# A change to a kernel

A Trainium2 kernel in raw Bass. Each change is traced through the code before it is run; then its result is given, and at the end why.

## The inputs

From the reference program:

~~~python
kernel_name = 'mk_dlrm_tower_d1_rec_r8_c2f529'
~~~

The reference program's inputs, by name, type and shape:

~~~text
dense_ctx: float32 [512, 16]
ids: int32 [512, 39]
tbl_0: float32 [12500, 32]
tbl_1: float32 [12500, 32]
tbl_2: float32 [12500, 32]
tbl_3: float32 [1000, 32]
tbl_4: float32 [1250, 32]
tbl_5: float32 [1000, 32]
tbl_6: float32 [125000, 32]
tbl_7: float32 [1000, 32]
tbl_8: float32 [12500, 32]
tbl_9: float32 [12500, 32]
tbl_10: float32 [125000, 32]
tbl_11: float32 [1000, 32]
tbl_12: float32 [125000, 32]
tbl_13: float32 [12500, 32]
tbl_14: float32 [125000, 32]
tbl_15: float32 [12500, 32]
tbl_16: float32 [12500, 32]
tbl_17: float32 [125000, 32]
tbl_18: float32 [1250, 32]
tbl_19: float32 [1250, 32]
tbl_20: float32 [12500, 32]
tbl_21: float32 [125000, 32]
tbl_22: float32 [1000, 32]
tbl_23: float32 [1000, 32]
tbl_24: float32 [1250, 32]
tbl_25: float32 [1250, 32]
tbl_26: float32 [12500, 32]
tbl_27: float32 [1250, 32]
tbl_28: float32 [1000, 32]
tbl_29: float32 [1250, 32]
tbl_30: float32 [1250, 32]
tbl_31: float32 [1000, 32]
tbl_32: float32 [12500, 32]
tbl_33: float32 [12500, 32]
tbl_34: float32 [12500, 32]
tbl_35: float32 [1000, 32]
tbl_36: float32 [1250, 32]
tbl_37: float32 [1000, 32]
tbl_38: float32 [12500, 32]
W_top1: float32 [416, 512]
b_top1: float32 [512]
W_top2: float32 [512, 256]
b_top2: float32 [256]
W_top3: float32 [256, 1]
L0_rec_W0: float32 [1521, 200]
L0_rec_W1: float32 [3900, 200]
L0_rec_W2: float32 [3900, 200]
L0_rec_b0: float32 [200]
L0_rec_b1: float32 [200]
L0_rec_b2: float32 [200]
~~~

## The kernel

This version passes the check below. Lines that stand in the diff are not repeated here, as marked.

~~~python
from contextlib import ExitStack
import concourse.bass as bass
from concourse import mybir
F32 = mybir.dt.float32
F32R = mybir.dt.float32r
I32 = mybir.dt.int32
U32 = mybir.dt.uint32
ALU = mybir.AluOpType
ACT = mybir.ActivationFunctionType
AX = mybir.AxisListType
BATCH, FIELDS, DIM = 512, 39, 32
HIDDEN, MIX = 100, 200
CONTEXT, TOP1, TOP2 = 16, 512, 256
P = 128
GROUPS, FIELD_TILES = 5, 8
LANES, HIDDEN_TILES = 25, 4
ROWS = GROUPS * LANES
CHUNK_BATCH = 8
CHUNK = CHUNK_BATCH * DIM
CHUNKS = BATCH // CHUNK_BATCH
BLOCKS = CHUNK // P
GATHERS = 3
GATHER = FIELDS * CHUNK_BATCH // GATHERS
assert GATHER * GATHERS == FIELDS * CHUNK_BATCH and GATHER <= P
UNIT = 4
UNITS_OF_LAYER = [FIELD_TILES // UNIT, FIELD_TILES * HIDDEN_TILES // UNIT, FIELD_TILES * HIDDEN_TILES // UNIT]
UNITS_PER_STEP = sum(UNITS_OF_LAYER)
PASSES_PER_STEP = 3
WHOLE = {1: 3}
# ... lines 30 to 36 stand in the diff
NUMBER = {p: n for n, p in enumerate(ORDER)}
IS_WHOLE = [WHOLE.get(layer) == n for layer, _ in ORDER for n in range(UNITS_OF_LAYER[layer])]
FIRST_UNIT = {p: sum(UNITS_OF_LAYER[q[0]] for q in ORDER[:n]) for n, p in enumerate(ORDER)}
LOOP_FIRST = 3
class Pass:
    def __init__(self, layer, chunk, like=None):
        self.layer, self.chunk = layer, chunk
# ... lines 44 to 50 stand in the diff
            return NUMBER[layer, self.chunk - back]
        return self.chunk * PASSES_PER_STEP + (NUMBER[layer, self.like - back] - self.like * PASSES_PER_STEP)
    def unit(self, n=0):
        first = FIRST_UNIT[self.layer, self.like] + n
        return first if self.fixed else self.chunk * UNITS_PER_STEP + (first - self.like * UNITS_PER_STEP)
    def whole(self, n):
        return WHOLE.get(self.layer) == n
    def split(self, n, fixed=False):
        first = IS_WHOLE[:FIRST_UNIT[self.layer, self.like] + n].count(False)
        return first if self.fixed or fixed else self.chunk * SPLIT_PER_STEP + (first - self.like * SPLIT_PER_STEP)
    def slot(self, n):
        return self.split(n, fixed=True) % SLOTS
    def before_in_slot(self, n):
        unit = FIRST_UNIT[self.layer, self.like] + n
        same = [u for u in range(unit) if IS_WHOLE[u] == self.whole(n)]
        places = 1 if self.whole(n) else SLOTS
# ... lines 67 to 96 stand in the diff
            like = LOOP_FIRST + s
            run(Segment(step_passes(c + s, like), step_passes(c + s - 1, like - 1), Pass(1, c + s + 1, like + 1)))
    last = CHUNKS - 1
    run(Segment([Pass(1, last), Pass(2, last - 1), Pass(2, last)], step_passes(last - 1, last - 1)))
def pair_runs():
    runs = []
    for g in range(GROUPS):
        for lane in range(3 * FIELD_TILES):
            field = FIELD_TILES * ((g + lane // FIELD_TILES) % GROUPS) + lane % FIELD_TILES
            p = g * LANES + lane
            if field >= FIELDS:
                continue
            if runs and runs[-1][0] + runs[-1][2] == p and runs[-1][1] + runs[-1][2] == field:
                runs[-1][2] += 1
            else:
# ... lines 112 to 132 stand in the diff
        def sb(stack, name, shape, dt=F32):
            return stack.enter_context(nc.sbuf_tensor(name, shape, dt))
        def sem(name):
            return whole.enter_context(nc.semaphore(name))
        x_rows = nc.dram_tensor("x_rows", (CHUNKS, FIELDS, CHUNK), F32, kind="Internal").ap()
        w = [sb(whole, f"w{layer}_split", [P, (UNITS_OF_LAYER[layer] - (layer in WHOLE)) * UNIT, 2, MIX], F32R)
             for layer in range(3)]
        w_whole = sb(whole, "w_whole", [P, len(WHOLE), UNIT, MIX])
        mixed = sb(whole, "mixed", [P, 4, BATCH])
        sums = sb(whole, "sums", [P, 4, CHUNK_BATCH])
        hidden_bias = sb(whole, "hidden_bias", [P, 2, HIDDEN_TILES])
        direct_bias = sb(whole, "direct_bias", [P, 4])
        top1_bias = sb(whole, "top1_bias", [P, TOP1 // P])
        top2_bias = sb(whole, "top2_bias", [P, TOP2 // P])
        ident = sb(whole, "ident", [P, P])
        all_ids = sb(whole, "all_ids", [P, CHUNKS, GATHERS], I32)
        first_rows = sb(whole, "first_rows", [P, GATHERS], I32)
        rows_now = sb(whole, "rows_now", [P, GATHERS], I32)
        gathered = sb(whole, "gathered", [P, GATHERS, DIM])
        with ExitStack() as main:
            fields = [None] * SLOTS
            fields[1] = sb(main, "fields1", [P, FIELD_TILES, CHUNK])
            hidden1 = sb(main, "hidden1", [P, HIDDEN_TILES, CHUNK])
            fields[0] = sb(main, "fields0", [P, FIELD_TILES, CHUNK])
            pair = sb(main, "pair", [P, CHUNK])
            z = [sb(main, f"z{n}", [P, UNIT, CHUNK]) for n in range(SLOTS)]
            z_hi = [sb(main, f"z_hi{n}", [P, UNIT, CHUNK], F32R) for n in range(SLOTS)]
            z_lo = [sb(main, f"z_lo{n}", [P, UNIT, CHUNK], F32R) for n in range(SLOTS)]
            z_whole = sb(main, "z_whole", [P, UNIT, CHUNK])
            cross = sb(main, "cross", [P, BLOCKS, MIX])
            total = sb(main, "total", [P, BLOCKS, MIX])
# ... lines 164 to 170 stand in the diff
        top1 = sb(closing, "top1", [P, 4, TOP1])
        top1_context = sb(closing, "top1_context", [P, TOP1])
        context = sb(closing, "context", [P, BATCH])
        top2 = sb(closing, "top2", [P, TOP1 // P, TOP2])
        top3 = sb(closing, "top3", [P, TOP2 // P])
        t1 = sb(closing, "t1", [P, TOP1 // P, BATCH])
        t2 = sb(closing, "t2", [P, TOP2 // P, BATCH])
# ... lines 178 to 184 stand in the diff
        w_lo_made = sem("w_lo_made")
        small_loaded = sem("small_loaded")
        ids_loaded = sem("ids_loaded")
        padding_zero = sem("padding_zero")
        rows_made = sem("rows_made")
        rows_gathered = sem("rows_gathered")
        rows_stored = sem("rows_stored")
        fields_loaded = sem("fields_loaded")
        pair_loaded = sem("pair_loaded")
        products_made = sem("products_made")
        hi_made = sem("hi_made")
        lo_made = sem("lo_made")
        units_mixed = sem("units_mixed")
        cross_copied = sem("cross_copied")
        totals_made = sem("totals_made")
        totals_spread = sem("totals_spread")
        passes_turned = sem("passes_turned")
# ... lines 202 to 208 stand in the diff
        waits_passed = {"sp": sem("sp_waits_passed"), "pool": sem("pool_waits_passed")}
        block = whole.enter_context(nc.Block())
        def wait_alone(engine, name, semaphore, count):
            engine.wait_ge(semaphore, count)
# ... lines 213 to 222 stand in the diff
                wait_alone(sp, "sp", rows_stored, c * 16 + 16)
                for g in range(GROUPS):
                    n = min(FIELD_TILES, FIELDS - FIELD_TILES * g)
                    rows = x_rows[bass.ds(c, 1), FIELD_TILES * g:FIELD_TILES * g + n, :]
                    sp.dma_start(fields[like % SLOTS][LANES * g:LANES * (g + 1), 0:n, :],
                                 rows.to_broadcast([LANES, n, CHUNK])).then_inc(fields_loaded, 16)
                for p, f, n in PAIR_RUNS:
                    sp.dma_start(pair[p:p + n, :],
                                 x_rows[bass.ds(c, 1), f:f + n, :].rearrange("c f s -> (c f) s")
                                 ).then_inc(pair_loaded, 16)
            def store_sums(p):
# ... lines 234 to 262 stand in the diff
                        last_user = Pass(0, 1) if p.fixed and p.chunk == 1 else Pass(2, p.chunk - 2, p.like - 2)
                        wait_alone(sp, "sp", products_made, last_user.unit(last_user.units))
# ... lines 265 to 276 stand in the diff
            sp.dma_start(out, y_row[0:1, :]).then_inc(y_stored, 16)
            sp.wait_ge(y_stored, 16)
        @block.gpsimd
        def _(pool):
            pool.wait_ge(ids_loaded, 32)
            with pool.Fori(0, CHUNKS) as c:
                pool.tensor_tensor(rows_now[0:GATHER, :],
                                   all_ids[0:GATHER, bass.ds(c, 1), :].rearrange("p c q -> p (c q)"),
                                   first_rows[0:GATHER, :], ALU.add).then_inc(rows_made, 1)
                wait_alone(pool, "pool", rows_made, c + 1)
                for q in range(GATHERS):
                    pool.indirect_dma_start(
                        out=gathered[0:GATHER, q, :], out_offset=None, in_=table,
                        in_offset=bass.IndirectOffsetOnAxis(ap=rows_now[0:GATHER, q:q + 1].bitcast(U32), axis=0),
                    ).then_inc(rows_gathered, 16)
                wait_alone(pool, "pool", rows_gathered, c * (16 * GATHERS) + 16 * GATHERS)
                pool.dma_start(x_rows[bass.ds(c, 1), :, :].rearrange("c f (b d) -> (c f b) d", d=DIM)
                               .rearrange("(q p) d -> p q d", p=GATHER),
                               gathered[0:GATHER]).then_inc(rows_stored, 16)
                wait_alone(pool, "pool", rows_stored, c * 16 + 16)
        @block.scalar
        def _(act):
            act.dma_start(all_ids[0:GATHER], ids).then_inc(ids_loaded, 16)
# ... lines 300 to 312 stand in the diff
                if p.before_in_slot(n) is not None:
                    act.wait_ge(units_mixed, p.before_in_slot(n))
                act.activation(z_hi[p.slot(n)][0:ROWS], z[p.slot(n)][0:ROWS], ACT.Copy).then_inc(hi_made, 1)
            def copy_cross(p):
                act.wait_ge(units_mixed, p.unit(p.units))
                act.activation(cross[:], mix[p.bank][:, :, MIX:2 * MIX], ACT.Copy).then_inc(cross_copied, 1)
            def spread_total(p):
                act.wait_ge(totals_made, p.number() + 1)
                for b in range(BLOCKS):
                    lanes = total[:, b, 0:HIDDEN].rearrange("p (j l) -> p j l", j=HIDDEN_TILES).unsqueeze(2)
                    last = act.activation(spread[:, b].rearrange("p j (g l) -> p j g l", g=GROUPS),
                                          lanes.to_broadcast([P, HIDDEN_TILES, GROUPS, LANES]), ACT.Copy)
                last.then_inc(totals_spread, 1)
# ... lines 326 to 334 stand in the diff
                turned = turned_direct(p)
                for half, k in enumerate(range(rows.start, rows.stop)):
                    last = act.activation(turned[:, half], turned[:, half], ACT.Relu,
# ... lines 338 to 344 stand in the diff
                        copy_cross(ended[ADD])
                    if SPREAD in ended and ended[SPREAD].layer < 2:
# ... lines 347 to 387 stand in the diff
                    if n == 0:
                        dve.wait_ge(pair_loaded, p.chunk * (16 * len(PAIR_RUNS)) + 16 * len(PAIR_RUNS))
                        dve.wait_ge(fields_loaded, p.chunk * (16 * GROUPS) + 16 * GROUPS)
                    other = pair[0:ROWS, :]
# ... lines 392 to 398 stand in the diff
                elif not p.fixed or p.split(n) >= SLOTS:
                    dve.wait_ge(lo_made, p.split(n) + 1 - SLOTS)
                place = z_whole if p.whole(n) else z[p.slot(n)]
                dve.tensor_tensor(place[0:ROWS], fields[p.like % SLOTS][0:ROWS, i:i + UNIT, :],
                                  other.unsqueeze(1).to_broadcast([ROWS, UNIT, CHUNK]),
                                  ALU.mult).then_inc(products_made, 1)
            def make_lo(p, n):
                dve.wait_ge(hi_made, p.split(n) + 1)
                if p.before_in_slot(n) is not None:
                    dve.wait_ge(units_mixed, p.before_in_slot(n))
                dve.tensor_tensor(z_lo[p.slot(n)][0:ROWS], z[p.slot(n)][0:ROWS],
                                  z_hi[p.slot(n)][0:ROWS].bitcast(F32), ALU.subtract).then_inc(lo_made, 1)
            def add_cross(p):
                dve.wait_ge(cross_copied, p.number() + 1)
                if not p.fixed or p.number() > 0:
                    dve.wait_ge(passes_turned, p.number())
                dve.tensor_tensor(total[:], mix[p.bank][:, :, 0:MIX], cross[:], ALU.add).then_inc(totals_made, 1)
            def sum_columns(p):
                dve.wait_ge(passes_activated, p.number() + 1)
                if not p.fixed or p.chunk > 0:
                    dve.wait_ge(sums_stored[p.layer], p.chunk * 16)
                dve.tensor_reduce(sums[0:HIDDEN, direct_rows(p.layer), :],
                                  turned_direct(p).rearrange("p h (b d) -> p h b d", d=DIM),
                                  AX.X, ALU.add).then_inc(passes_summed, 1)
# ... lines 423 to 429 stand in the diff
                        add_cross(ended[ADD])
                    if SUM in ended:
# ... lines 432 to 454 stand in the diff
                        pe.wait_ge(whole_loaded, 16 * len(WHOLE))
                    for k in range(UNIT):
                        for b in range(BLOCKS):
                            mm = pe.matmul(mix[p.bank][:, b, 0:MIX], z_whole[0:ROWS, k, P * b:P * (b + 1)],
                                           w_whole[0:ROWS, list(WHOLE).index(p.layer), k, :], start=False,
# ... lines 460 to 473 stand in the diff
                mm.then_inc(units_mixed, 1)
            def hidden_passes(p):
                before = sum(q[0] < 2 for q in ORDER[:NUMBER[p.layer, p.like]])
                return before if p.fixed else p.chunk * 2 + (before - 2 * p.like)
            def turn(p):
                if p.layer < 2:
# ... lines 480 to 485 stand in the diff
                            at = CHUNK * (j % 2) + P * b
                            pe.transpose(mix[p.bank][0:ROWS, j // 2, at:at + P], spread[:, b, j, :], ident[:])
                    halves = range(2) if p.layer == 2 else (1,)
                    for h, half in enumerate(halves):
                        last = pe.transpose(turned_direct(p)[:, h, P * b:P * (b + 1)],
# ... lines 491 to 524 stand in the diff
    def given(name):
        return np.asarray(inputs[name])
    tables = [given(f"tbl_{f}") for f in range(FIELDS)]
    starts = np.cumsum([0] + [t.shape[0] for t in tables[:-1]]).astype(np.int32)
    by_row = np.repeat(starts, CHUNK_BATCH).reshape(GATHERS, GATHER)
    by_chunk = given("ids").reshape(CHUNKS, CHUNK_BATCH, FIELDS).transpose(0, 2, 1).reshape(CHUNKS, GATHERS, GATHER)
    arrays = {
        "table": np.concatenate(tables),
        "dense_t": np.ascontiguousarray(given("dense_ctx").T),
        "ids": np.ascontiguousarray(by_chunk.transpose(2, 0, 1)),
        "table_start": np.ascontiguousarray(by_row.T),
# ... lines 536 to 542 stand in the diff
        for turn in range(3):
            other = (g + turn) % GROUPS
# ... lines 545 to 560 stand in the diff
    arrays["bias_direct"] = np.ascontiguousarray(
        np.stack([biases[0][HIDDEN:], biases[1][HIDDEN:], biases[2][:HIDDEN], biases[2][HIDDEN:]], axis=1))
    arrays["w_top1"] = given("W_top1")
    arrays["b_top1"] = np.ascontiguousarray(given("b_top1").reshape(TOP1 // P, P).T)
    arrays["w_top2"] = given("W_top2")
    arrays["b_top2"] = np.ascontiguousarray(given("b_top2").reshape(TOP2 // P, P).T)
    arrays["w_top3"] = np.ascontiguousarray(given("W_top3").reshape(TOP2 // P, P).T)
    return arrays
def kernel(**inputs):
    import concourse.bacc as bacc
    from concourse.bass_utils import run_bass_kernel_spmd
    nc = bacc.Bacc("TRN2", target_bir_lowering=False, num_devices=1)
    arrays = lay_out(inputs)
    aps = {name: nc.dram_tensor(name, a.shape, mybir.dt.from_np(a.dtype), kind="ExternalInput").ap()
           for name, a in arrays.items()}
    out = nc.dram_tensor("out", (BATCH, 1), F32, kind="ExternalOutput").ap()
    tower(nc, out=out.rearrange("b one -> one b"), **aps)
    result = run_bass_kernel_spmd(nc, [arrays], core_ids=[0])
    return result.results[0]["out"]
~~~

## The check

Each version is built for the chip and then run in the instruction-level simulator with its race detector on. The run must end, and the outputs must be finite and agree with the reference within bounds. A version can fail by a data race, a semaphore race, a deadlock, NaN or inf, wrong values, a read of memory that it has not written, or a refusal by the build. The simulator fills memory that was never written with NaN and refuses most reads of bytes that still belong to an earlier tile.

## Change 1, to the kernel above

~~~diff
--- before.py
+++ after.py
@@ -30,7 +30,7 @@
 SPLIT_PER_STEP = UNITS_PER_STEP - len(WHOLE)
 SLOTS = 3
 ADD, SPREAD, TURN, ACTIVATE, SUM = SLOTS, SLOTS + 1, 3, SLOTS + 3, SLOTS + 4
-ORDER = [(0, 0), (1, 0), (0, 1)]
+ORDER = [(0, 0), (0, 1), (1, 0)]
 for _c in range(1, CHUNKS - 1):
     ORDER += [(1, _c), (0, _c + 1), (2, _c - 1)]
 ORDER += [(1, CHUNKS - 1), (2, CHUNKS - 2), (2, CHUNKS - 1)]
@@ -44,7 +44,7 @@
         self.fixed = isinstance(chunk, int)
         self.like = chunk if self.fixed else like
         self.units = UNITS_OF_LAYER[layer]
-        self.bank = 0 if self.fixed and (layer, chunk) == ORDER[-1] else layer
+        self.bank = {(0, 1): 2, ORDER[-1]: 0}.get((layer, chunk) if self.fixed else None, layer)
     def number(self, layer=None, back=0):
         layer = self.layer if layer is None else layer
         if self.fixed:
@@ -67,30 +67,35 @@
         return None if len(same) < places else self.unit(n) + (same[-places] + 1 - unit)
 def step_passes(c, like):
     return [Pass(1, c, like), Pass(0, c + 1, like + 1), Pass(2, c - 1, like - 1)]
+class Idle:
+    def __init__(self, units):
+        self.units = units
 class Segment:
-    def __init__(self, passes, behind=(), ahead=None, fresh=False, weights=range(0)):
-        self.passes, self.behind, self.ahead = passes, list(behind), ahead
-        self.fresh, self.weights = fresh, weights
+    def __init__(self, passes, behind=(), ahead=None, fresh=False, pieces=None):
+        self.steps = passes
+        self.passes, self.behind, self.ahead = [p for p in passes if isinstance(p, Pass)], list(behind), ahead
+        self.fresh, self.pieces = fresh, pieces or {}
     def timeline(self):
-        units = [(p, n) for p in self.passes for n in range(p.units)]
+        units = [(p if isinstance(p, Pass) else None, n) for p in self.steps for n in range(p.units)]
         ends, at = {}, 0
         for p in reversed(self.behind):
             at -= p.units
             ends[at + p.units - 1] = p
         at = 0
-        for p in self.passes:
+        for p in self.steps:
             at += p.units
-            ends[at - 1] = p
+            if isinstance(p, Pass):
+                ends[at - 1] = p
         following = units[1:] + [(self.ahead, 0) if self.ahead else (None, 0)]
         steps = [(p, n, q, m) for (p, n), (q, m) in zip(units, following)]
         if not self.ahead:
             steps += [(None, 0, None, 0)] * SUM
         for k, (p, n, q, m) in enumerate(steps):
-            yield p, n, q, m, {k - e: done for e, done in ends.items() if k > e}
+            yield p, n, q, m, {k - e: done for e, done in ends.items() if k > e}, self.pieces.get(k, ())
 def run_segments(engine, run):
-    run(Segment([Pass(0, 0)], fresh=True, weights=PIECES_1))
-    run(Segment([Pass(1, 0), Pass(0, 1)], fresh=True, weights=PIECES_2))
-    run(Segment(step_passes(1, 1), (), Pass(1, 2), fresh=True))
+    opening = [Pass(0, 0), Pass(0, 1), Idle(ACTIVATE - UNITS_OF_LAYER[0] - 1), Pass(1, 0)]
+    run(Segment(opening, (), Pass(1, 1), fresh=True, pieces=PIECES_AFTER))
+    run(Segment(step_passes(1, 1), opening[:2] + opening[3:], Pass(1, 2)))
     run(Segment(step_passes(2, 2), step_passes(1, 1), Pass(1, 3)))
     with engine.Fori(LOOP_FIRST, CHUNKS - 1 - (SLOTS - 1), SLOTS) as c:
         for s in range(SLOTS):
@@ -112,21 +117,14 @@
                 runs.append([p, field, 1])
     return runs
 PAIR_RUNS = pair_runs()
-PIECES = [(0, 0)] + [(layer, j) for layer in (1, 2) for j in range(HIDDEN_TILES)]
-PIECES_1 = range(1, 1 + HIDDEN_TILES)
-PIECES_2 = range(1 + HIDDEN_TILES, 1 + 2 * HIDDEN_TILES)
-def raw_place(n):
-    return (0, 1) if n == 0 else ((n - 1) % 2, 2 + (n - 1) // 2)
-def piece_tiles(n):
-    layer, j = PIECES[n]
-    whole_tile = WHOLE[layer] * UNIT if layer in WHOLE else None
-    first = FIELD_TILES * j
-    if whole_tile is None or first + FIELD_TILES <= whole_tile:
-        return slice(0, FIELD_TILES), slice(first, first + FIELD_TILES)
-    if first < whole_tile:
-        return slice(0, whole_tile - first), slice(first, whole_tile)
-    return slice(0, FIELD_TILES), slice(first - UNIT, first - UNIT + FIELD_TILES)
-assert FIELD_TILES == 2 * UNIT and 0 not in WHOLE and all(n % 2 for n in WHOLE.values())
+PIECES = [(layer, n) for layer in range(3) for n in range(UNITS_OF_LAYER[layer]) if WHOLE.get(layer) != n]
+RAWS = 3
+PIECES_BEFORE = range(0, 8)
+PIECES_AFTER = {1: range(8, 11), 4: range(11, 12), 5: range(12, 13), 6: range(13, 14), 8: range(14, 15),
+                9: range(15, 16), 10: range(16, len(PIECES))}
+def split_places(layer, n):
+    first = UNIT * (n - (n > WHOLE.get(layer, n)))
+    return slice(first, first + UNIT)
 def tower(nc, table, dense_t, ids, table_start, identity, w0, w0_mirror, w1, w2, bias_hidden, bias_direct,
           w_top1, b_top1, w_top2, b_top2, w_top3, out):
     with ExitStack() as whole:
@@ -164,7 +162,8 @@
             spread = sb(main, "spread", [P, BLOCKS, HIDDEN_TILES, ROWS])
             hidden2 = [sb(main, "hidden2_0", [P, HIDDEN_TILES, CHUNK])]
             with ExitStack() as opening:
-                raw = [sb(opening, f"raw{n}", [P, FIELD_TILES, MIX]) for n in range(2)]
+                raw = [sb(opening, f"raw{n}", [P, UNIT, MIX]) for n in range(RAWS)]
+            mirror = [z[n + 1][:, :, 0:MIX] for n in range(UNITS_OF_LAYER[0])]
             fields[2] = sb(main, "fields2", [P, FIELD_TILES, CHUNK])
             hidden2 += [sb(main, f"hidden2_{n}", [P, HIDDEN_TILES, CHUNK]) for n in (1, 2)]
         closing = whole.enter_context(ExitStack())
@@ -178,7 +177,8 @@
         y_row = sb(closing, "y_row", [P, BATCH])
         mix = [whole.enter_context(nc.psum_tensor(f"mix{n}", [P, BLOCKS, 2 * CHUNK], F32)) for n in range(3)]
         direct = [whole.enter_context(nc.psum_tensor(f"direct{n}", [P, 2 * CHUNK], F32)) for n in range(2)]
-        raw_loaded = [sem(f"raw_loaded{n}") for n in range(2)]
+        raw_loaded = [sem(f"raw_loaded{n}") for n in range(RAWS)]
+        mirror_loaded = sem("mirror_loaded")
         w0_folded = sem("w0_folded")
         whole_loaded = sem("whole_loaded")
         w_hi_made = sem("w_hi_made")
@@ -202,7 +202,7 @@
         passes_activated = sem("passes_activated")
         passes_summed = sem("passes_summed")
         sums_stored = [sem(f"sums_stored{n}") for n in range(3)]
-        top_loaded = sem("top_loaded")
+        top1_loaded, top23_loaded = sem("top1_loaded"), sem("top23_loaded")
         t1_mixed, t1_made = sem("t1_mixed"), sem("t1_made")
         t2_mixed, t2_made = sem("t2_mixed"), sem("t2_made")
         y_mixed, y_made, y_stored = sem("y_mixed"), sem("y_made"), sem("y_stored")
@@ -213,10 +213,16 @@
             engine.sem_inc(waits_passed[name], 1)
         def direct_rows(layer):
             return slice(2, 4) if layer == 2 else slice(layer, layer + 1)
+        def hidden_of(p):
+            if p.layer == 1:
+                return hidden2[p.like % SLOTS]
+            return hidden2[2] if p.fixed and p.chunk == 0 else hidden1
         def turned_direct(p):
             if p.layer == 2:
                 return mix[p.bank][0:HIDDEN, 0, :].rearrange("p (h s) -> p h s", h=2)
             return direct[p.layer][0:HIDDEN, 0:CHUNK].unsqueeze(1)
+        def t1_bank(m):
+            return mix[1 + m // 2][:, m % 2]
         @block.sync
         def _(sp):
             def load_fields(c, like):
@@ -234,29 +240,31 @@
                 wait_alone(sp, "sp", passes_summed, p.number() + 1)
                 sp.dma_start(mixed[0:HIDDEN, direct_rows(p.layer), bass.ds(p.chunk * CHUNK_BATCH, CHUNK_BATCH)],
                              sums[0:HIDDEN, direct_rows(p.layer), :]).then_inc(sums_stored[p.layer], 16)
-            sp.dma_start(raw[0][0:ROWS], w0[:, 0]).then_inc(raw_loaded[0], 16)
-            sp.dma_start(raw[1][0:ROWS], w0_mirror[:, 0]).then_inc(raw_loaded[1], 16)
+            def load_raw(n):
+                layer, unit = PIECES[n]
+                if n >= RAWS:
+                    sp.wait_ge(w_lo_made, n + 1 - RAWS)
+                sp.dma_start(raw[n % RAWS][0:ROWS], (w0, w1, w2)[layer][:, unit]).then_inc(raw_loaded[n % RAWS], 16)
+            for n in range(UNITS_OF_LAYER[0]):
+                load_raw(n)
+                sp.dma_start(mirror[n][0:ROWS], w0_mirror[:, n]).then_inc(mirror_loaded, 16)
+            load_raw(2)
             for k, layer in enumerate(WHOLE):
-                j, half = divmod(WHOLE[layer], 2)
-                source = (w1, w2)[layer - 1]
-                sp.dma_start(w_whole[0:ROWS, k], source[:, j, UNIT * half:UNIT * (half + 1)]
-                             ).then_inc(whole_loaded, 16)
+                sp.dma_start(w_whole[0:ROWS, k], (w0, w1, w2)[layer][:, WHOLE[layer]]).then_inc(whole_loaded, 16)
             for tile, source in [(hidden_bias[0:ROWS], bias_hidden), (direct_bias[0:HIDDEN], bias_direct),
                                  (top1_bias[:], b_top1), (top2_bias[:], b_top2)]:
                 sp.dma_start(tile, source).then_inc(small_loaded, 16)
             sp.dma_start(ident[:], identity).then_inc(small_loaded, 16)
+            for n in PIECES_BEFORE[3:]:
+                load_raw(n)
             sp.wait_ge(padding_zero, 3)
             load_fields(0, 0)
-            def load_raw(n):
-                layer, j = PIECES[n]
-                sp.wait_ge(w_lo_made, max(n - 1, 1))
-                tiles, _ = piece_tiles(n)
-                sp.dma_start(raw[raw_place(n)[0]][0:ROWS, tiles], (w1, w2)[layer - 1][:, j, tiles]
-                             ).then_inc(raw_loaded[raw_place(n)[0]], 16)
-            for n in PIECES_1:
+            for n in range(PIECES_BEFORE.stop, PIECES_BEFORE.stop + 6):
                 load_raw(n)
             sp.wait_ge(products_made, UNITS_OF_LAYER[0])
             load_fields(1, 1)
+            for n in range(PIECES_BEFORE.stop + 6, len(PIECES)):
+                load_raw(n)
             def run(segment):
                 for p in segment.passes:
                     if p.layer == 1 and (not p.fixed or 0 < p.chunk < CHUNKS - 1):
@@ -265,12 +273,13 @@
                         load_fields(p.chunk + 1, p.like + 1)
                 for p in segment.behind[-1:] + (segment.passes[:-1] if segment.ahead else segment.passes):
                     store_sums(p)
-                if segment.weights == PIECES_1:
-                    load_raw(PIECES_2[0])
-                    load_raw(PIECES_2[1])
-                if segment.weights == PIECES_2:
-                    load_raw(PIECES_2[2])
-                    load_raw(PIECES_2[3])
+                    if segment.ahead is None and p.layer == 1:
+                        sp.wait_ge(products_made, p.unit(p.units))
+                        sp.dma_start(top1[0:HIDDEN], w_top1[0:4 * HIDDEN, :].rearrange("(k p) n -> p k n", p=HIDDEN)
+                                     ).then_inc(top1_loaded, 16)
+                        sp.dma_start(top1_context[0:CONTEXT], w_top1[4 * HIDDEN:, :]).then_inc(top1_loaded, 16)
+                        sp.dma_start(context[0:CONTEXT], dense_t).then_inc(top1_loaded, 16)
+                if segment.pieces:
                     sp.wait_ge(padding_zero, 4)
             run_segments(sp, run)
             sp.wait_ge(y_made, 1)
@@ -300,13 +309,12 @@
             act.dma_start(first_rows[0:GATHER], table_start).then_inc(ids_loaded, 16)
             def split_weights(pieces):
                 for n in pieces:
-                    buffer, loads = raw_place(n)
-                    tiles, places = piece_tiles(n)
-                    if n == 0:
-                        act.wait_ge(w0_folded, 1)
+                    layer, unit = PIECES[n]
+                    if layer == 0:
+                        act.wait_ge(w0_folded, n + 1)
                     else:
-                        act.wait_ge(raw_loaded[buffer], 16 * loads)
-                    act.activation(w[PIECES[n][0]][0:ROWS, places, 0, :], raw[buffer][0:ROWS, tiles], ACT.Copy
+                        act.wait_ge(raw_loaded[n % RAWS], 16 * (n // RAWS) + 16)
+                    act.activation(w[layer][0:ROWS, split_places(layer, unit), 0, :], raw[n % RAWS][0:ROWS], ACT.Copy
                                    ).then_inc(w_hi_made, 1)
             def make_hi(p, n):
                 act.wait_ge(products_made, p.unit(n) + 1)
@@ -326,9 +334,8 @@
             def activate(p):
                 act.wait_ge(passes_turned, p.number() + 1)
                 if p.layer < 2:
-                    tiles = hidden1 if p.layer == 0 else hidden2[p.like % SLOTS]
                     for j in range(HIDDEN_TILES):
-                        act.activation(tiles[0:ROWS, j, :],
+                        act.activation(hidden_of(p)[0:ROWS, j, :],
                                        mix[p.bank][0:ROWS, j // 2, CHUNK * (j % 2):CHUNK * (j % 2 + 1)], ACT.Relu,
                                        bias=hidden_bias[0:ROWS, p.layer, j:j + 1])
                 rows = direct_rows(p.layer)
@@ -338,7 +345,7 @@
                                           bias=direct_bias[0:HIDDEN, k:k + 1])
                 last.then_inc(passes_activated, 1)
             def run(segment):
-                for p, n, _, _, ended in segment.timeline():
+                for p, n, _, _, ended, pieces in segment.timeline():
                     if ACTIVATE in ended:
                         activate(ended[ACTIVATE])
                     if ADD in ended:
@@ -347,41 +354,41 @@
                         spread_total(ended[SPREAD])
                     if p and not p.whole(n):
                         make_hi(p, n)
-                split_weights(segment.weights)
-            split_weights(range(1))
+                    split_weights(pieces)
+            split_weights(PIECES_BEFORE)
             act.wait_ge(small_loaded, 16 * 5)
             run_segments(act, run)
             act.wait_ge(products_made, CHUNKS * UNITS_PER_STEP)
-            act.dma_start(top1[0:HIDDEN], w_top1[0:4 * HIDDEN, :].rearrange("(k p) n -> p k n", p=HIDDEN)
-                          ).then_inc(top_loaded, 16)
-            act.dma_start(top1_context[0:CONTEXT], w_top1[4 * HIDDEN:, :]).then_inc(top_loaded, 16)
-            act.dma_start(context[0:CONTEXT], dense_t).then_inc(top_loaded, 16)
-            act.dma_start(top2[:], w_top2.rearrange("(k p) n -> p k n", p=P)).then_inc(top_loaded, 16)
-            act.dma_start(top3[:], w_top3).then_inc(top_loaded, 16)
+            act.dma_start(top2[:], w_top2.rearrange("(k p) n -> p k n", p=P)).then_inc(top23_loaded, 16)
+            act.dma_start(top3[:], w_top3).then_inc(top23_loaded, 16)
             for m in range(TOP1 // P):
                 act.wait_ge(t1_mixed, m + 1)
-                act.activation(t1[:, m], mix[m // 2][:, m % 2], ACT.Relu, bias=top1_bias[:, m:m + 1]).then_inc(t1_made, 1)
+                act.activation(t1[:, m], t1_bank(m), ACT.Relu, bias=top1_bias[:, m:m + 1]).then_inc(t1_made, 1)
             for m in range(TOP2 // P):
                 act.wait_ge(t2_mixed, m + 1)
-                act.activation(t2[:, m], mix[2][:, m], ACT.Relu, bias=top2_bias[:, m:m + 1]).then_inc(t2_made, 1)
+                act.activation(t2[:, m], direct[m][:], ACT.Relu, bias=top2_bias[:, m:m + 1]).then_inc(t2_made, 1)
             act.wait_ge(y_mixed, 1)
-            act.activation(y_row[0:1, :], direct[0][0:1, :], ACT.Copy).then_inc(y_made, 1)
+            act.activation(y_row[0:1, :], mix[0][0:1, 0, :], ACT.Copy).then_inc(y_made, 1)
         @block.vector
         def _(dve):
             first_row = (FIELDS // FIELD_TILES) * LANES // 32 * 32
             dve.memset(pair[:], 0.0).then_inc(padding_zero, 1)
             for n in range(2):
                 dve.memset(fields[n][first_row:P, FIELD_TILES - 1, :], 0.0).then_inc(padding_zero, 1)
-            dve.wait_ge(raw_loaded[0], 16)
-            dve.wait_ge(raw_loaded[1], 16)
-            dve.tensor_tensor(raw[0][0:ROWS], raw[0][0:ROWS], raw[1][0:ROWS], ALU.add).then_inc(w0_folded, 1)
+            for n in range(UNITS_OF_LAYER[0]):
+                dve.wait_ge(raw_loaded[n], 16)
+                dve.wait_ge(mirror_loaded, 16 * UNITS_OF_LAYER[0])
+                dve.tensor_tensor(raw[n][0:ROWS], raw[n][0:ROWS], mirror[n][0:ROWS], ALU.add).then_inc(w0_folded, 1)
             def split_weights(pieces):
                 for n in pieces:
-                    split = w[PIECES[n][0]]
-                    tiles, places = piece_tiles(n)
+                    layer, unit = PIECES[n]
+                    split = w[layer][0:ROWS, split_places(layer, unit)]
                     dve.wait_ge(w_hi_made, n + 1)
-                    dve.tensor_tensor(split[0:ROWS, places, 1, :], raw[raw_place(n)[0]][0:ROWS, tiles],
-                                      split[0:ROWS, places, 0, :].bitcast(F32), ALU.subtract).then_inc(w_lo_made, 1)
+                    dve.tensor_tensor(split[:, :, 1, :], raw[n % RAWS][0:ROWS], split[:, :, 0, :].bitcast(F32),
+                                      ALU.subtract).then_inc(w_lo_made, 1)
+                    if n == len(PIECES) - 1:
+                        dve.wait_ge(w_lo_made, len(PIECES))
+                        dve.memset(fields[2][first_row:P, FIELD_TILES - 1, :], 0.0).then_inc(padding_zero, 1)
             def make_products(p, n):
                 j, i = divmod(n * UNIT, FIELD_TILES)
                 if p.layer == 0:
@@ -392,7 +399,7 @@
                 else:
                     if n == 0:
                         dve.wait_ge(passes_activated, p.number(p.layer - 1) + 1)
-                    other = (hidden1 if p.layer == 1 else hidden2[p.like % SLOTS])[0:ROWS, j, :]
+                    other = hidden_of(Pass(p.layer - 1, p.chunk, p.like))[0:ROWS, j, :]
                 if p.whole(n):
                     if p.before_in_slot(n) is not None:
                         dve.wait_ge(units_mixed, p.before_in_slot(n))
@@ -423,7 +430,7 @@
             def run(segment):
                 if segment.fresh:
                     make_products(segment.passes[0], 0)
-                for p, n, q, m, ended in segment.timeline():
+                for p, n, q, m, ended, pieces in segment.timeline():
                     if q:
                         make_products(q, m)
                     if ADD in ended:
@@ -432,23 +439,19 @@
                         sum_columns(ended[SUM])
                     if p and not p.whole(n):
                         make_lo(p, n)
-                split_weights(segment.weights)
-                if segment.weights == PIECES_2:
-                    dve.wait_ge(w_lo_made, len(PIECES))
-                    dve.memset(fields[2][first_row:P, FIELD_TILES - 1, :], 0.0).then_inc(padding_zero, 1)
-            split_weights(range(1))
+                    split_weights(pieces)
+            split_weights(PIECES_BEFORE)
             run_segments(dve, run)
         @block.tensor
         def _(pe):
             def mix_unit(p, n):
-                if n == 0:
-                    if p.fixed:
-                        pe.wait_ge(w_lo_made, 1 if p.layer == 0 else len(PIECES) if p.layer == 2 else 2)
-                    if not p.fixed or p.chunk > 0:
-                        banks_last = p.number(back=1) if p.bank == p.layer else p.number(layer=p.bank)
-                        pe.wait_ge(passes_summed, banks_last + 1)
-                if p.fixed and (p.layer, p.chunk) == (1, 0) and n % 2 == 0:
-                    pe.wait_ge(w_lo_made, 2 + n // 2)
+                if n == 0 and p.layer == 2 and p.fixed and p.chunk == 0:
+                    pe.wait_ge(passes_summed, NUMBER[0, 1] + 1)
+                elif n == 0 and not (p.fixed and (p.layer, p.chunk) in ORDER[:3]):
+                    banks_last = p.number(back=1) if p.bank == p.layer else p.number(layer=p.bank)
+                    pe.wait_ge(passes_summed, banks_last + 1)
+                if p.fixed and p.chunk == 0 and not p.whole(n):
+                    pe.wait_ge(w_lo_made, PIECES.index((p.layer, n)) + 1)
                 if p.whole(n):
                     pe.wait_ge(products_made, p.unit(n) + 1)
                     if p.fixed:
@@ -460,14 +463,14 @@
                                            stop=(n == p.units - 1 and k == UNIT - 1), skip_group_check=True)
                     mm.then_inc(units_mixed, 1)
                     return
-                first = n * UNIT - (UNIT if n > WHOLE.get(p.layer, n) else 0)
+                weights = w[p.layer][0:ROWS, split_places(p.layer, n)]
                 for made, part, columns in ((hi_made, z_hi, 2), (lo_made, z_lo, 1)):
                     pe.wait_ge(made, p.split(n) + 1)
                     for k in range(UNIT):
                         for b in range(BLOCKS):
                             mm = pe.matmul(mix[p.bank][:, b, 0:columns * MIX],
                                            part[p.slot(n)][0:ROWS, k, P * b:P * (b + 1)],
-                                           w[p.layer][0:ROWS, first + k, 0:columns, :].rearrange("p c n -> p (c n)"),
+                                           weights[:, k, 0:columns, :].rearrange("p c n -> p (c n)"),
                                            start=(n == 0 and k == 0 and part is z_hi),
                                            stop=(n == p.units - 1 and k == UNIT - 1 and part is z_lo),
                                            skip_group_check=True)
@@ -480,6 +483,8 @@
                     pe.wait_ge(totals_spread, hidden_passes(p) + 1)
                 else:
                     pe.wait_ge(totals_made, p.number() + 1)
+                if p.fixed and (p.layer, p.chunk) == (0, 1):
+                    pe.wait_ge(passes_summed, 1)
                 for b in range(BLOCKS):
                     if p.layer < 2:
                         for j in range(HIDDEN_TILES):
@@ -491,34 +496,38 @@
                                             total[:, b, HIDDEN * half:HIDDEN * (half + 1)], ident[:])
                 last.then_inc(passes_turned, 1)
             def run(segment):
-                for p, n, _, _, ended in segment.timeline():
+                for p, n, _, _, ended, pieces in segment.timeline():
                     if TURN in ended:
                         turn(ended[TURN])
                     if p:
                         mix_unit(p, n)
             pe.wait_ge(small_loaded, 16 * 5)
             run_segments(pe, run)
-            pe.wait_ge(top_loaded, 16 * 5)
-            for n in range(3):
-                pe.wait_ge(sums_stored[n], 16 * CHUNKS)
+            pe.wait_ge(top1_loaded, 16 * 3)
+            pe.wait_ge(sums_stored[0], 16 * CHUNKS)
+            pe.wait_ge(sums_stored[1], 16 * CHUNKS)
             for m in range(TOP1 // P):
                 columns = slice(P * m, P * (m + 1))
-                pe.matmul(mix[m // 2][:, m % 2], top1_context[0:CONTEXT, columns], context[0:CONTEXT, :],
-                          start=True, stop=False)
-                for k in range(4):
-                    mm = pe.matmul(mix[m // 2][:, m % 2], top1[0:HIDDEN, k, columns], mixed[0:HIDDEN, k, :],
+                pe.matmul(t1_bank(m), top1_context[0:CONTEXT, columns], context[0:CONTEXT, :], start=True, stop=False)
+                for k in range(2):
+                    pe.matmul(t1_bank(m), top1[0:HIDDEN, k, columns], mixed[0:HIDDEN, k, :], start=False, stop=False)
+            pe.wait_ge(sums_stored[2], 16 * CHUNKS)
+            for m in range(TOP1 // P):
+                for k in range(2, 4):
+                    mm = pe.matmul(t1_bank(m), top1[0:HIDDEN, k, P * m:P * (m + 1)], mixed[0:HIDDEN, k, :],
                                    start=False, stop=(k == 3))
                 mm.then_inc(t1_mixed, 1)
+            pe.wait_ge(top23_loaded, 16 * 2)
             for m in range(TOP2 // P):
                 for k in range(TOP1 // P):
                     if m == 0:
                         pe.wait_ge(t1_made, k + 1)
-                    mm = pe.matmul(mix[2][:, m], top2[:, k, P * m:P * (m + 1)], t1[:, k], start=(k == 0),
+                    mm = pe.matmul(direct[m][:], top2[:, k, P * m:P * (m + 1)], t1[:, k], start=(k == 0),
                                    stop=(k == TOP1 // P - 1))
                 mm.then_inc(t2_mixed, 1)
             for k in range(TOP2 // P):
                 pe.wait_ge(t2_made, k + 1)
-                mm = pe.matmul(direct[0][0:1, :], top3[:, k:k + 1], t2[:, k], start=(k == 0), stop=(k == TOP2 // P - 1))
+                mm = pe.matmul(mix[0][0:1, 0, :], top3[:, k:k + 1], t2[:, k], start=(k == 0), stop=(k == TOP2 // P - 1))
             mm.then_inc(y_mixed, 1)
 def lay_out(inputs):
     import numpy as np
@@ -536,7 +545,7 @@
         "identity": np.eye(P, dtype=np.float32),
     }
     raw = given("L0_rec_W0").reshape(FIELDS, FIELDS, MIX)
-    w0 = np.zeros((ROWS, 1, FIELD_TILES, MIX), raw.dtype)
+    w0 = np.zeros((ROWS, FIELD_TILES, MIX), raw.dtype)
     w0_mirror = np.zeros_like(w0)
     for g in range(GROUPS):
         m = slice(FIELD_TILES * g, min(FIELD_TILES * (g + 1), FIELDS))
@@ -545,16 +554,16 @@
             n = slice(FIELD_TILES * other, min(FIELD_TILES * (other + 1), FIELDS))
             p = g * LANES + turn * FIELD_TILES
             rows = slice(p, p + n.stop - n.start)
-            w0[rows, 0, 0:m.stop - m.start] = raw[m, n].transpose(1, 0, 2)
+            w0[rows, 0:m.stop - m.start] = raw[m, n].transpose(1, 0, 2)
             if turn:
-                w0_mirror[rows, 0, 0:m.stop - m.start] = raw[n, m]
-    arrays["w0"], arrays["w0_mirror"] = w0, w0_mirror
+                w0_mirror[rows, 0:m.stop - m.start] = raw[n, m]
+    arrays["w0"], arrays["w0_mirror"] = (a.reshape(ROWS, -1, UNIT, MIX) for a in (w0, w0_mirror))
     for layer in (1, 2):
         raw = given(f"L0_rec_W{layer}").reshape(FIELDS, HIDDEN, MIX)
         padded = np.zeros((GROUPS * FIELD_TILES, HIDDEN, MIX), raw.dtype)
         padded[:FIELDS] = raw
         tiled = padded.reshape(GROUPS, FIELD_TILES, HIDDEN_TILES, LANES, MIX).transpose(0, 3, 2, 1, 4)
-        arrays[f"w{layer}"] = np.ascontiguousarray(tiled.reshape(ROWS, HIDDEN_TILES, FIELD_TILES, MIX))
+        arrays[f"w{layer}"] = np.ascontiguousarray(tiled.reshape(ROWS, -1, UNIT, MIX))
     biases = [given(f"L0_rec_b{n}") for n in range(3)]
     by_lane = np.stack([b[:HIDDEN].reshape(HIDDEN_TILES, LANES).T for b in biases[:2]], axis=1)
     arrays["bias_hidden"] = np.ascontiguousarray(np.tile(by_lane, (GROUPS, 1, 1)))
~~~

### Trace

1. The hunks in order.
 - `ORDER` starts (0,0), (0,1), (1,0). Pass (0,1) accumulates in `mix[2]`.
 - `Idle` and per-step `pieces` enter `timeline`. One opening segment replaces two.
 - `PIECES` become half-size units, with three `raw` buffers and `split_places`.
 - `mirror` aliases `z[1]` and `z[2]`. `raw_loaded` has three semaphores, and `mirror_loaded` is new.
 - `top_loaded` is split in two. `hidden_of` puts chunk 0's hidden tile in `hidden2[2]`, and `t1_bank` uses `mix[1]` and `mix[2]`.
 - SP gets a new order of `load_raw` and `load_fields`. The `top1` loads move to SP.
 - ACT and DVE call `split_weights(pieces)` inside the timeline. The PE waits on `w_lo_made` are per unit.
 - The closing matmuls use `mix[1]`, `mix[2]`, `direct` and `mix[0]`. `lay_out` reshapes the weights.

2. Numbers. `UNITS_OF_LAYER` is 2, 8, 8 and `WHOLE` is {1: 3}. `PIECES` therefore has 2 + 7 + 8 = 17 entries: 0–1 for layer 0, 2–8 for layer 1, 9–16 for layer 2. The keys of `PIECES_AFTER` (1: 8–10, 4: 11, 5: 12, 6: 13, 8: 14, 9: 15, 10: 16) cover 8 to 16 once each. Weight slots agree: `split_places(1, 4)` is slice(12, 16), and unit 7 ends at 28 = 7 * 4.

3. Do the aliased buffers collide? Each `raw` is 4 * 200 * 4 = 3200 bytes, 9600 in all. After `opening` closes, `fields2` takes bytes 0–8192 of that region, `hidden2_1` 8192–12288 and `hidden2_2` 12288–16384. Chunk 0's hidden tile is in `hidden2[2]`, clear of `raw`. `hidden2_1` overlaps `raw[2]`, but it is first written by the activation of (1,1), in the next segment. Space does not grow, because 16384 exceeds 9600.

4. Is the mirror read before it lands, or overwritten too early? DVE waits `raw_loaded[n]` at 16 and `mirror_loaded` at 32, which is the full count of both DMAs, before each fold. The products into `z[1]` and `z[2]` come later on VectorE, behind its waits on `w_hi_made` in `split_weights(PIECES_BEFORE)`, and ACT makes those high halves of pieces 0 and 1 only after waiting `w0_folded` for the folds. This closes.

5. Buffer reuse in `raw`. `load_raw(n)` for n >= 3 waits `w_lo_made >= n - 2`, so the low half of piece n - 3 is made. ACT waits 16 * (n // 3) + 16 on the slot's own semaphore, and the next load into that slot is issued only after the previous piece was consumed. No increment from a later load can meet an earlier wait.

6. The opening timeline. `ACTIVATE` is 6, so the idle part is 6 - 2 - 1 = 3 units. Steps: k=0,1 are (0,0); k=2,3 are (0,1); k=4–6 idle; k=7–14 are (1,0). With `following = units[1:]`, step k=1 has p=(0,0), n=1 and q=(0,1), m=0.

7. DVE by hand. `split_weights(PIECES_BEFORE)` makes the low halves of pieces 0–7, so `w_lo_made` reaches 8. `fresh` makes product (0,0) unit 0. At k=0 DVE makes product (0,0) unit 1, then low part 0. At k=1 the body begins with `if q: make_products(q, m)`, the product (0,1) unit 0. For layer 0 at n == 0 this holds `dve.wait_ge(pair_loaded, ...)` and `dve.wait_ge(fields_loaded, p.chunk * (16 * GROUPS) + 16 * GROUPS)`, with chunk 1 a count of 160. Only the last statement of that body, `split_weights(pieces)`, processes pieces 8–10.

8. SP by hand. It loads raw 0–2 and then 3–7, waiting `w_lo_made` 1 to 5. It waits for the padding and issues `load_fields(0, 0)`. Then comes `for n in range(PIECES_BEFORE.stop, PIECES_BEFORE.stop + 6)`, which is n = 8 to 13. The wait is `sp.wait_ge(w_lo_made, n + 1 - RAWS)`: 6 for n=8, 7 for n=9, 8 for n=10, 9 for n=11. `load_fields(1, 1)` stands after this loop and after the wait `products_made >= 2`.

9. Can `w_lo_made` reach 9 before `load_fields(1, 1)`? The ninth increment is the low half of piece 8. On DVE it stands behind the product of (0,1) unit 0, which needs `fields_loaded` 160. Only `load_fields(1, 1)` can bring that count from 80 to 160, and SP issues it after passing `load_raw(11)`, `load_raw(12)` and `load_raw(13)`. SP waits for DVE at 9 with the counter at 8, and DVE waits for SP at 160 with the counter at 80.

10. Is there another producer? `w_lo_made` is incremented only in DVE's `split_weights`. The printed loads in SP's `run` come after this loop and concern layer-1 passes of a positive chunk. ACT can make the high half of piece 8, but that does not raise `w_lo_made`. GpSimd only fills `x_rows`. The cycle has no way out and depends on no timing.

11. The closing part, briefly. `top1` lies over `fields1`, last used by chunk 61 (61 % 3 = 1), and the contexts lie over `hidden1`, last read by products of (1,63). The wait on `products_made` covers both. `mix[2]` is last read by the sum of (2,62), at seven steps past its end. `add_cross` of (2,63) is at eleven steps past that same end, and PE's turn waits for its `totals_made`. `direct` is covered by `sums_stored[0]` and `sums_stored[1]`, and `mix[0]` by `sums_stored[2]`.

12. Weighing. The new aliases and bank moves examined are ordered. The opening order of SP against DVE closes a cycle on every schedule: SP stops at `load_raw(11)` and DVE stops before the product of (0,1) unit 0. The forecast is a run that never ends, stopped in the opening before any pass on chunk 1.

Verdict before the run: it deadlocks (chance of passing: 3 in 100).

### Result

The version deadlocked.

~~~text
DeadlockException: Deadlock detected!
simulate(): machine quiescent with 41 timeline(s) still parked — deadlock:
  core 0 I-1348: parked on SemWait { wait: SyncWait { sync_type: semaphore, id: 115, ant_name: Some("pair_loaded"), wait_mode: sem_ge_imm, wait_value: Some(224), wait_reg: None }, receive_overhead_ns: 11 }
  core 0 I-2515: parked on SemWait { wait: SyncWait { sync_type: semaphore, id: 118, ant_name: Some("lo_made"), wait_mode: sem_ge_imm, wait_value: Some(2), wait_reg: None }, receive_overhead_ns: 29 }
~~~

## Trying a fix

Step 9 found this cycle. I-1348 is DVE's product (0,1) unit 0, parked on the `pair_loaded` wait that stands before `fields_loaded` 160: seven `PAIR_RUNS` give 224 for chunk 1. `lo_made` 2 is PE waiting behind it. The repair moves `load_raw(11)` to `load_raw(13)` after `load_fields(1, 1)`.

~~~diff
--- before.py
+++ after.py
@@ -260,9 +260,9 @@
             sp.wait_ge(padding_zero, 3)
             load_fields(0, 0)
-            for n in range(PIECES_BEFORE.stop, PIECES_BEFORE.stop + 6):
+            for n in range(PIECES_BEFORE.stop, PIECES_BEFORE.stop + RAWS):
                 load_raw(n)
             sp.wait_ge(products_made, UNITS_OF_LAYER[0])
             load_fields(1, 1)
-            for n in range(PIECES_BEFORE.stop + 6, len(PIECES)):
+            for n in range(PIECES_BEFORE.stop + RAWS, len(PIECES)):
                 load_raw(n)
             def run(segment):
~~~

Pieces 8 to 10 need `w_lo_made` 6 to 8, all made before DVE's first product, so SP reaches `load_fields(1, 1)`. Pieces 11 to 16 then need 9 to 14; the last comes at k=6, before DVE's sum of (0,1) at k=10 needs the store that SP issues afterwards. Each piece is still loaded once and no space changes. The remaining risk is a race in the moved banks or closing loads that the deadlock hid; none shows in the printed lines. Chance of passing: 88 in 100.

The patched version deadlocked.

~~~text
DeadlockException: Deadlock detected!
simulate(): machine quiescent with 11 timeline(s) still parked — deadlock:
  Core 0: DVE waits for ACT, ACT waits for PE, PE waits for DVE.
  The program has branches, so an instruction said to be still to come may never run.
  Core 0: DVE is stuck at I-1452 (EventSemaphore, just before kernel.py:416): hi_made (Sem117) is 14 and must be >= 15. ACT I-617 (Activation, kernel.py:323) would add 1, but ACT is stuck at it; 104 more instructions would add to it.
  Core 0: ACT is stuck at I-617 (Activation, kernel.py:323): units_mixed (Sem119) is 12 and must be >= 13. PE I-2743 (Matmult, kernel.py:471) would add 1, but comes 16 instructions after I-2726, where PE is stuck; 113 more instructions would add to it.
[cut]
~~~

### A second try, on top of the first

The first fault is gone; one it hid now shows. `hi_made` 15 is the high half of (1,1) unit 4, split index 14. Its slot last held (1,1) unit 0, global unit 12, so ACT needs `units_mixed` 13. PE has none of that unit's 16 matmuls done. Its first wait there is `passes_summed` 3, the sum of (1,0), which shares `mix[1]`. DVE takes that sum at k=6 but stops at k=4 for `hi_made`. The new `ORDER` puts (1,0) directly before (1,1). PE's own line is cut off. A repair must separate their banks. `mix[0]` is free: PE's turn of (0,1) already waits for the sum of (0,0). Then (1,1) needs no bank wait, and (0,2) must wait for (1,0). Draining the opening by dropping its `ahead` would also start the `top1` loads early.

~~~diff
--- before.py
+++ after.py
@@ -45,5 +45,5 @@
         self.like = chunk if self.fixed else like
         self.units = UNITS_OF_LAYER[layer]
-        self.bank = {(0, 1): 2, ORDER[-1]: 0}.get((layer, chunk) if self.fixed else None, layer)
+        self.bank = {(0, 1): 2, (1, 0): 0, ORDER[-1]: 0}.get((layer, chunk) if self.fixed else None, layer)
     def number(self, layer=None, back=0):
         layer = self.layer if layer is None else layer
@@ -446,7 +446,7 @@
         def _(pe):
             def mix_unit(p, n):
-                if n == 0 and p.layer == 2 and p.fixed and p.chunk == 0:
-                    pe.wait_ge(passes_summed, NUMBER[0, 1] + 1)
-                elif n == 0 and not (p.fixed and (p.layer, p.chunk) in ORDER[:3]):
+                if n == 0 and p.fixed and (p.layer, p.chunk) in ((0, 2), (2, 0)):
+                    pe.wait_ge(passes_summed, NUMBER[1, 0] + 1)
+                elif n == 0 and not (p.fixed and (p.layer, p.chunk) in ORDER[:4]):
                     banks_last = p.number(back=1) if p.bank == p.layer else p.number(layer=p.bank)
                     pe.wait_ge(passes_summed, banks_last + 1)
~~~

PE can mix (1,1) unit 0 in the unused `mix[1]`, which frees ACT and then DVE. The sum of (1,0) at k=6 comes before (0,2) needs `mix[0]` at k=8, and (2,0) starts later still. `direct[1]` stays ordered, since DVE adds (1,1) at k=10 after that sum. The turn and activation take `p.bank` for the hidden half, so they follow the move. A race or deadlock further on, in the loop or the closing part, remains possible. Chance of passing: 84 in 100.

The patched version passed the check.

The run confirms both edits together; the second was tested only on top of the first, and the patched version was not run on a chip. It cures both deadlocks. The waits on (1,0) before (0,2) and (2,0) add no order: DVE makes their products after that sum. The second try's "A repair must separate their banks" is too strict: `Idle` units after `Pass(1, 0)`, enough that its sum comes before (1,1) is mixed, are another place (not run). The first try's "The remaining risk is a race" is false: a second deadlock remained, and its lines were printed.

## Why change 1 failed

Two rules decide the version. First, a queue must not wait for a count whose increment stands behind a load that the same queue issues later. Before the change, DVE split the next pieces after the segment of (0,0) alone, with no chunk 1 product in front, so SP could pass the raw loads that stand before `load_fields(1, 1)`.

Second, where a bank is mixed again only after the sum of its last pass, as `mix_unit` waits here, that sum must not stand behind work that waits for the new mixing. Before the change, the segment of (1,0) and (0,1) had no `ahead`, so its `SUM` extra steps drained it before (1,1) began. The single opening segment has `Pass(1, 1)` as `ahead`. In the next one PE waits for the sum of (1,0) before unit 0 of (1,1), but with three slots DVE's low half of unit 4 at k=4 needs unit 0 mixed, and the sum stands behind it at k=6. More slots alone would not help: PE's own turn of (1,0), which the sum also needs, stands at k=2, behind PE's wait at k=0.

A chip would hang too: the Trainium skill's page on debugging hangs names unsatisfiable semaphore waits as a cause.

The trace in hindsight. The forecast was right and its cycle is real, but it was not the only one. Steps 7 to 9 decided the first. Step 9 is false in "DVE waits for SP at 160 with the counter at 80": the `pair_loaded` wait comes first in `make_products`, so DVE is parked there at 224 with 112 arrived. Step 7 had quoted both waits but computed only the `fields_loaded` count. Step 12 calls the bank moves examined ordered, but no step tested the opening's banks: neither (0,1) in `mix[2]` nor (1,0) directly before (1,1) in `mix[1]`, where the second deadlock lay. The last run passed with the closing banks of step 11 as the change placed them, so they hold in the patched version.

To carry over. When weight preparation is moved into a pipelined timeline, place each counted wait of the loading queue against the increment that meets it, and check whether that increment stands behind a wait for a load the same queue issues later. When a drain between segments goes, do the same for each wait that frees a bank.
